# A change to a kernel

A Trainium2 kernel in raw Bass. Each change is traced through the code before it is run; then its result is given, and at the end why.

## The inputs

The reference program's inputs, by name, type and shape:

~~~text
x: float32 [64, 256, 256]
adj: float32 [256, 256]
L0_gnn_W1: float32 [256, 512]
L0_gnn_W2: float32 [512, 1024]
L0_gnn_W3: float32 [1024, 256]
L1_gnn_W1: float32 [256, 128]
L1_gnn_b1: float32 [128]
L1_gnn_W2: float32 [128, 256]
L1_gnn_b2: float32 [256]
~~~

## The kernel

This version passes the check below. Parts that the changes do not touch are left out, as marked.

~~~python
from contextlib import ExitStack
import concourse.bass as bass
from concourse import mybir
F32 = mybir.dt.float32
ALU = mybir.AluOpType
ACT = mybir.ActivationFunctionType
AX = mybir.AxisListType
P = 128
N = 256
NB = N // P
LAST = N - 2
C0 = 16
KS = 20
ROUNDS = 2
REFINE = 2
UNROLL = 15
LN_EPS = 1e-5
HOUSE = 12
TURN = 4 * UNROLL + 4
STURM0 = TURN * ((N - 1) // UNROLL) + 5
STURM = STURM0 + 4
VTURN = 3 * UNROLL + 4
S_UNITS = 8
CONSTS = 14
SLOTS2 = 8
STEPS = 18
LEVELS = 4
NEAR = 1e-12
DEFLATE = 0.45 * 8 * 2.0 ** -24 / 2 ** 0.5
def gnn_spectral_kernel(nc, x, adj, g_w1, g_w2, g_w3, s_w1, s_b1, s_w2, s_b2, out):
    B = x.shape[0]
    F = x.shape[2]
    H1 = g_w1.shape[1]
    H2 = g_w2.shape[1]
    HS = s_w1.shape[1]
    FB, H1B, H2B = F // P, H1 // P, H2 // P
    xrows = x.rearrange("n (b p) f -> n p b f", p=P)
    outrows = out.rearrange("n (b p) f -> n p b f", p=P)
    x1_dram = nc.dram_tensor("x1_dram", (B, N, F), F32, kind="Internal").ap()
    x1rows = x1_dram.rearrange("n (b p) f -> n p b f", p=P)
    with ExitStack() as ctx:
        def sb(name, shape):
            return ctx.enter_context(nc.sbuf_tensor(name, shape, F32))
        def pb(name, shape):
            return ctx.enter_context(nc.psum_tensor(name, shape, F32))
        def sem(name):
            return ctx.enter_context(nc.semaphore(name))
        ones = sb("ones", [P, P])
        ident = sb("ident", [P, NB, N])
        below = sb("below", [P, NB, N])
        cut = sb("cut", [P, KS])
        cut0 = sb("cut0", [P, C0])
        points0 = sb("points0", [P, C0])
        cnt0 = sb("cnt0", [P, C0])
        found0 = sb("found0", [P, NB, 4])
        index = sb("index", [P, NB])
        w1 = sb("w1", [P, FB, H1])
        w2 = sb("w2", [P, H1B, H2])
        w3 = sb("w3", [P, H2B, F])
        v1 = sb("v1", [P, FB, HS])
        v2 = sb("v2", [P, F])
        c1 = sb("c1", [P, 1])
        c2 = sb("c2", [P, F])
        mhalf = sb("mhalf", [P, NB])
        coef = sb("coef", [P, 4, NB])
        tiny = sb("tiny", [P, 1])
        pad = sb("pad", [P, N])
        guard = sb("guard", [P, 2 * NB])
        adj_sb = sb("adj_sb", [P, NB, N])
        adjT = sb("adjT", [P, NB, N])
        weightT = sb("weightT", [P, NB, N])
        A = sb("A", [P, NB, N])
        tmp = sb("tmp", [P, NB, N])
        QT = sb("QT", [P, NB, N])
        prod = sb("prod", [P, NB, N])
        small = sb("small", [P, 16, NB])
        xe = sb("xe", [P, NB, 2])
        u = sb("u", [P, NB])
        un = sb("un", [P, NB])
        pn = sb("pn", [P, NB])
        w = sb("w", [P, NB])
        sc = sb("sc", [P, 12])
        Eb = sb("Eb", [P, N])
        Db = sb("Db", [P, N])
        ne2 = sb("ne2", [P, N])
        Eabs = sb("Eabs", [P, N])
        points = sb("points", [P, NB, KS])
        piv = sb("piv", [P, UNROLL + 1, NB * KS])
        negs = sb("negs", [P, UNROLL, NB * KS])
        nec = sb("nec", [P, UNROLL])
        pinv = sb("pinv", [P, NB * KS])
        cnt = sb("cnt", [P, NB * KS])
        below_j = sb("below_j", [P, NB, KS])
        found = sb("found", [P, NB])
        lo = sb("lo", [P, NB])
        step = sb("step", [P, 1])
        lam = sb("lam", [P, NB])
        ext = sb("ext", [P, 8])
        Y = sb("Y", [P, N, NB])
        qc = sb("qc", [P, UNROLL + 1, 2 * NB])
        rc = sb("rc", [P, UNROLL, 2 * NB])
        nefc = sb("nefc", [P, UNROLL, 2 * NB])
        NEfb = sb("NEfb", [P, N, 2 * NB])
        Qfb = sb("Qfb", [P, N, 2 * NB])
        Rfb = sb("Rfb", [P, N, 2 * NB])
        gam = sb("gam", [P, N, NB])
        gmin = sb("gmin", [P, NB])
        hot = sb("hot", [P, NB, N])
        mul_up = sb("mul_up", [P, NB, N])
        mul_dn = sb("mul_dn", [P, NB, N])
        up = sb("up", [P, NB, N])
        dn = sb("dn", [P, NB, N])
        Z = sb("Z", [P, NB, N])
        Zsq = sb("Zsq", [P, NB, N])
        nrm = sb("nrm", [P, 6, NB])
        lev = sb("lev", [P, 6, NB, 16])
        sgn = sb("sgn", [P, 4, NB])
        thr = sb("thr", [P, 2])
        T = sb("T", [P, NB, N])
        R = sb("R", [P, NB, N])
        E = sb("E", [P, NB, N])
        delta = sb("delta", [P, NB, N])
        winv = sb("winv", [P, NB, N])
        lamrow = sb("lamrow", [P, N])
        Zt = sb("Zt", [P, NB, N])
        U = sb("U", [P, NB, N])
        UT = sb("UT", [P, NB, N])
        xl = sb("xl", [P, 2, NB, F])
        xr = sb("xr", [P, 2, NB, F])
        xin = sb("xin", [P, SLOTS2, NB, F])
        h = sb("h", [P, 2, NB, F])
        h2 = sb("h2", [P, 4, NB, F])
        stat = sb("stat", [P, 2, 6, NB])
        aggT = sb("aggT", [P, 2, FB, N])
        hid = sb("hid", [P, 2, NB, H1])
        agg2T = sb("agg2T", [P, 2, H1B, N])
        hid2T = sb("hid2T", [P, 2, H2B, N])
        g3 = sb("g3", [P, 2, NB, F])
        res = sb("res", [P, 2, NB, F])
        bn = sb("bn", [P, 2, NB, 6])
        mv = sb("mv", [P, 2, NB, 2])
        rs = sb("rs", [P, 2, 4, NB])
        specT = sb("specT", [P, 2, FB, N])
        sh = sb("sh", [P, 2, N])
        so = sb("so", [P, 2, NB, F])
        ps = [pb(f"ps{i}", [P, 512]) for i in range(8)]
        p_sc, p_p, p_u, p_g = ps[0], ps[1], ps[2], ps[3]
        ring = ps[4:8]
        p2 = [ps[0:4], ps[4:8]]
        load_adj, load_w = sem("load_adj"), sem("load_w")
        load_xl = [sem(f"load_xl{i}") for i in range(2)]
        load_xr = [sem(f"load_xr{i}") for i in range(2)]
        load_x1 = [sem(f"load_x1_{i}") for i in range(SLOTS2)]
        consts, transposed, deg_ready, deg_root = sem("consts"), sem("transposed"), sem("deg_ready"), sem("deg_root")
        dis_ready, dis_rows, qt_init, setup_v = sem("dis_ready"), sem("dis_rows"), sem("qt_init"), sem("setup_v")
        col_ready, dots, root, house_v = sem("col_ready"), sem("dots"), sem("root"), sem("house_v")
        u_ready, pcol, prow, urow = sem("u_ready"), sem("pcol"), sem("prow"), sem("urow")
        pn_ready, kappa, grow, qprod, qt_done = sem("pn_ready"), sem("kappa"), sem("grow"), sem("qprod"), sem("qt_done")
        un_ready = sem("un_ready")
        diag_ready, diag_rows, tri_v, sturm_v, vec_v = sem("diag_ready"), sem("diag_rows"), sem("tri_v"), sem("sturm_v"), sem("vec_v")
        lam_ready, lam_top, z_root_in, z_root = sem("lam_ready"), sem("lam_top"), sem("z_root_in"), sem("z_root")
        z_ready, z_turned, zt_ready, u_made, u_saved, ut_saved = (
            sem("z_ready"), sem("z_turned"), sem("zt_ready"), sem("u_made"), sem("u_saved"), sem("ut_saved"))
        ln_sum, ln_mean, ln_sq, ln_p, h_ready = sem("ln_sum"), sem("ln_mean"), sem("ln_sq"), sem("ln_p"), sem("h_ready")
        cnt_ready, cnt_rows = sem("cnt_ready"), sem("cnt_rows")
        gram, tz_ready, e_ready, ze_ready = sem("gram"), sem("tz_ready"), sem("e_ready"), sem("ze_ready")
        w_ready, ln2_p, s_evac = sem("w_ready"), sem("ln2_p"), sem("s_evac")
        unit, evac, x1_ready, x1_saved = sem("unit"), sem("evac"), sem("x1_ready"), sem("x1_saved")
        ln2_v, h2_ready = sem("ln2_v"), sem("h2_ready")
        s_unit, s_agg, s_hid, s_out, fin_ready, stored = (
            sem("s_unit"), sem("s_agg"), sem("s_hid"), sem("s_out"), sem("fin_ready"), sem("stored"))
        LN_AT = (3, 10)
        FROM_ONE = (qprod, house_v, sturm_v, vec_v, evac, x1_ready, s_unit, s_out, fin_ready)
        primer = sb("primer", [P, len(FROM_ONE)])
        block = ctx.enter_context(nc.Block())
        def blocks(k0):
            return range(1 if k0 + 1 >= P else 0, NB)
        WITH_STEPS = LAST // STEPS
        GROUPS = [(0, 3), (3, 6), (6, 8), (8, 11), (11, WITH_STEPS)]
        TAIL = range(STEPS * WITH_STEPS, LAST)
        PAIRS = B // 2
        REFINE_AT, REFINE_EVERY, TURN_AT, VECTORS_AT = 14, 4, 56, 60
        FIRST_ROUND = WITH_STEPS + 4
        UNITS = [(s, j, q) for s, parts in
                 (("agg", 1), ("hid", NB), ("agg2", H1B // 2), ("hid2", H2B // 2), ("g3", 1), ("res", 1))
                 for j in range(2) for q in range(parts)]
        NU = len(UNITS)
        AT = {n: i for i, n in enumerate(UNITS)}
        SIZE = {"agg": 4, "hid": 4, "agg2": 4, "hid2": 8, "g3": 16, "res": 4}
        PARTS = {"agg": 1, "hid": 1, "agg2": 1, "hid2": 2, "g3": 4, "res": 1}
        FRAGS = [(i, p, PARTS[st]) for i, (st, _, _) in enumerate(UNITS) for p in range(PARTS[st])]
        SLOTS = (4, 1, 3)
        WORK = [(i, m, SIZE[st] // (2 if st == "hid" else SIZE[st])) for i, (st, _, _) in enumerate(UNITS)
                for m in range(2 if st == "hid" else SIZE[st])]
        BESIDE = [[[] for _ in SLOTS] for _ in range(STEPS)]
# ... lines 196 to 203 left out
        def completed(slot):
            return [i for i, m in slot if m == (2 if UNITS[i][0] == "hid" else SIZE[UNITS[i][0]]) - 1]
        @block.sync
        def _(sp):
# ... lines 208 to 213 left out
            def load(dst, sems, pair):
                for j in range(2):
                    sp.dma_start(dst[:, j, :, :], xrows[bass.ds(2 * pair + j, 1), :, :, :]
                                 .rearrange("o p b f -> p (o b) f")).then_inc(sems[j], 16)
            def save_pair(pair):
                sp.wait_ge(x1_ready, 2 * pair + 3)
                for j in range(2):
                    sp.dma_start(x1rows[bass.ds(2 * pair + j, 1), :, :, :].rearrange("o p b f -> p (o b) f"),
                                 xr[:, j, :, :]).then_inc(x1_saved, 16)
                sp.wait_ge(x1_saved, 32 * pair + 32)
# ... lines 224 to 234 left out
            def load_one(b, slot):
                sp.dma_start(xin[:, slot, :, :], x1rows[bass.ds(b, 1), :, :, :]
                             .rearrange("o p b f -> p (o b) f")).then_inc(load_x1[slot], 16)
            def store_one(b, slot):
                sp.wait_ge(fin_ready, b + 2)
                sp.dma_start(outrows[bass.ds(b, 1), :, :, :].rearrange("o p b f -> p (o b) f"),
                             xin[:, slot, :, :]).then_inc(stored, 16)
                sp.wait_ge(stored, 16 * b + 16)
# ... lines 243 to 252 left out
        def _(pool):
            pool.memset(ones[:, :], 1.0).then_inc(consts, 1)
            pool.memset(below[:, :, :], 1.0).then_inc(consts, 1)
            pool.memset(ident[:, :, :], 0.0).then_inc(consts, 1)
            pool.memset(mhalf[:, :], -0.5).then_inc(consts, 1)
# ... lines 258 to 263 left out
            pool.affine_select(out=ident[:, :, :], in_=ident[:, :, :], compare_op=ALU.not_equal, fill=1.0, base=0,
                               pattern=[[P, NB], [-1, N]], channel_multiplier=1).then_inc(consts, 1)
            pool.affine_select(out=below[:, :, :], in_=below[:, :, :], compare_op=ALU.is_gt, fill=0.0, base=0,
                               pattern=[[P, NB], [-1, N]], channel_multiplier=1).then_inc(consts, 1)
            pool.iota(cut[:, :], pattern=[[1, KS]], base=1, channel_multiplier=0,
# ... lines 269 to 273 left out
            pool.wait_ge(consts, CONSTS)
            pool.tensor_copy(QT[:, :, :], ident[:, :, :]).then_inc(qt_done, 1)
            def add_product(k, b0):
                pool.wait_ge(qprod, k + 2)
                pool.wait_ge(qt_done, k + 1)
                pool.tensor_tensor(QT[:, b0:NB, :], QT[:, b0:NB, :], prod[:, b0:NB, :], ALU.add).then_inc(qt_done, 1)
            def ln_minus_mean(pair, j):
                st = stat[:, j, :, :]
                n = 2 * pair + j
                pool.wait_ge(ln_sum, n + 1)
                pool.tensor_tensor(st[:, 1, :], st[:, 0, :], coef[:, 0, :], ALU.mult).then_inc(ln_mean, 1)
            def ln_scale(pair, j):
                st = stat[:, j, :, :]
                n = 2 * pair + j
                pool.wait_ge(ln_sq, n + 1)
                pool.tensor_tensor(st[:, 3, :], st[:, 2, :], coef[:, 1, :], ALU.mult).then_inc(ln_p, 1)
                pool.wait_ge(ln_p, 4 * n + 1)
                pool.tensor_tensor(st[:, 3, :], st[:, 3, :], coef[:, 2, :], ALU.add).then_inc(ln_p, 1)
                pool.wait_ge(ln_p, 4 * n + 2)
                pool.tensor_tensor(st[:, 4, :], st[:, 3, :], mhalf[:, :], ALU.pow).then_inc(ln_p, 1)
                pool.wait_ge(ln_p, 4 * n + 3)
                pool.tensor_tensor(st[:, 5, :], st[:, 1, :], st[:, 4, :], ALU.mult).then_inc(ln_p, 1)
            def add_x(pair, j):
                pool.wait_ge(load_xr[j], 16 * pair + 16)
                pool.wait_ge(evac, NU * pair + AT["res", j, 0] + 2)
                pool.tensor_tensor(xr[:, j, :, :], xr[:, j, :, :], res[:, j, :, :], ALU.add).then_inc(x1_ready, 1)
# ... lines 300 to 322 left out
            def ln2_scalars(pair, s):
                b = 2 * pair + s
                pool.wait_ge(ln2_v, 4 * NB * pair + 4 * NB)
                pool.tensor_tensor(rs[:, s, 0, :], mv[:, s, :, 1], coef[:, 2, :], ALU.add).then_inc(ln2_p, 1)
                pool.wait_ge(ln2_p, 4 * b + 1)
                pool.tensor_tensor(rs[:, s, 1, :], rs[:, s, 0, :], mhalf[:, :], ALU.pow).then_inc(ln2_p, 1)
                pool.wait_ge(ln2_p, 4 * b + 2)
                pool.tensor_tensor(rs[:, s, 2, :], mv[:, s, :, 0], rs[:, s, 1, :], ALU.mult).then_inc(ln2_p, 1)
                pool.wait_ge(ln2_p, 4 * b + 3)
                pool.tensor_tensor(rs[:, s, 3, :], rs[:, s, 2, :], coef[:, 3, :], ALU.mult).then_inc(ln2_p, 1)
# ... lines 333 to 336 left out
        def _(act):
            act.wait_ge(deg_ready, 1)
            act.activation(small[:, 3, :], small[:, 2, :], ACT.Sqrt).then_inc(deg_root, 1)
            def step_root(k):
                act.wait_ge(dots, k + 1)
                act.activation(sc[:, 0:1], p_sc[:, 0:1], ACT.Sqrt, bias=tiny[:, 0:1]).then_inc(root, 1)
            def step_product(k, bl):
                act.wait_ge(grow, k + 1)
                act.wait_ge(un_ready, k + 1)
                act.wait_ge(qt_done, k + 1)
                for b in bl:
                    ins = act.activation(prod[:, b, :], p_g[:, 0:N], ACT.Copy, scale=un[:, b:b + 1])
                ins.then_inc(qprod, 1)
            def ln_sums(pair, j):
                act.wait_ge(load_xl[j], 16 * pair + 16)
                for b in range(NB):
                    ins = act.activation(h[:, j, b, :], xl[:, j, b, :], ACT.Copy, accum_out=stat[:, j, 0, b:b + 1])
                ins.then_inc(ln_sum, 1)
            def ln_squares(pair, j):
                act.wait_ge(ln_mean, 2 * pair + j + 1)
                for b in range(NB):
                    ins = act.activation(h[:, j, b, :], xl[:, j, b, :], ACT.Square,
                                         bias=stat[:, j, 1, b:b + 1], accum_out=stat[:, j, 2, b:b + 1])
                ins.then_inc(ln_sq, 1)
            def ln_apply(pair, j):
                act.wait_ge(ln_p, 4 * (2 * pair + j) + 4)
                for b in range(NB):
                    ins = act.activation(h[:, j, b, :], xl[:, j, b, :], ACT.Relu,
                                         bias=stat[:, j, 5, b:b + 1], scale=stat[:, j, 4, b:b + 1])
                ins.then_inc(h_ready, 1)
            LN = (ln_sums, ln_squares, ln_apply)
            def evacuate(pair, i):
                stage, j, q = UNITS[i]
                dst = {"agg": lambda: aggT[:, j, :, :], "hid": lambda: hid[:, j, q:q + 1, :],
                       "agg2": lambda: agg2T[:, j, 2 * q:2 * q + 2, :],
                       "hid2": lambda: hid2T[:, j, 2 * q:2 * q + 2, :],
                       "g3": lambda: g3[:, j, :, :], "res": lambda: res[:, j, :, :]}[stage]()
                act.wait_ge(unit, NU * pair + i + 1)
                if stage == "res":
                    act.wait_ge(x1_ready, 2 * pair + j + 1)
                act.activation(dst.rearrange("p a n -> p (a n)"), ring[i % 4][:, :],
                               ACT.Relu if stage in ("hid", "hid2") else ACT.Copy).then_inc(evac, 1)
# ... lines 379 to 381 left out
            for first, last in GROUPS:
                with act.Fori(first, last) as t:
                    for s in range(STEPS):
                        k = STEPS * t + s
                        step_root(k)
                        for i in completed(BESIDE[s - 1][2]) if s else []:
                            evacuate(t, i)
                        for j, at in enumerate(LN_AT):
                            if 0 <= s - at < 6 and (s - at) % 2 == 0:
                                LN[(s - at) // 2](t + 1, j)
                        for i in completed(BESIDE[s][0]) + completed(BESIDE[s][1]):
                            evacuate(t, i)
# ... lines 394 to 399 left out
            def pair_body(pair, more):
                for i in range(NU):
                    evacuate(pair, i)
                    for j in range(2):
                        if more and AT["hid2", j, 0] <= i < AT["hid2", j, 0] + len(LN):
                            LN[i - AT["hid2", j, 0]](pair + 1, j)
# ... lines 406 to 411 left out
            def normalise(pair, slot):
                for j in range(2):
                    act.wait_ge(ln2_p, 4 * (2 * pair + j) + 4)
                    for r in range(NB):
                        ins = act.activation(h2[:, (slot + j) % 4, r, :], xin[:, slot + j, r, :], ACT.Relu,
                                             bias=rs[:, j, 3, r:r + 1], scale=rs[:, j, 1, r:r + 1])
                    ins.then_inc(h2_ready, 1)
            def second(pair, q, more):
                for j in range(2):
                    act.wait_ge(s_unit, S_UNITS * pair + 2 + j)
                    act.activation(specT[:, j, :, :].rearrange("p a n -> p (a n)"), p2[j][0][:, :],
                                   ACT.Copy).then_inc(s_evac, 1)
                for j in range(2):
                    act.wait_ge(s_unit, S_UNITS * pair + 4 + j)
                    act.activation(sh[:, j, :], p2[j][1][:, 0:N], ACT.Relu, bias=c1[:, 0:1]).then_inc(s_evac, 1)
                if more:
                    normalise(pair + 1, 2 * ((q + 1) % (SLOTS2 // 2)))
# ... lines 429 to 435 left out
        def _(dve):
            count = [0]
            def link(ins):
                count[0] += 1
                ins.then_inc(setup_v, 1)
                dve.wait_ge(setup_v, count[0])
            def flat(t):
                return t[:, :, :].rearrange("p b n -> p (b n)")
            link(dve.memset(tiny[:, :], 1e-30))
            dve.memset(xe[:, :, :], 0.0).then_inc(setup_v, 1)
            dve.memset(u[:, :], 0.0).then_inc(setup_v, 1)
            dve.memset(un[:, :], 0.0).then_inc(setup_v, 1)
            count[0] += 3
            dve.wait_ge(transposed, 1)
            dve.wait_ge(load_adj, 16)
            dve.wait_ge(consts, CONSTS)
            link(dve.tensor_copy(adjT[:, :, :].rearrange("p b n -> p (b n)"), ps[7][:, :]))
            dve.tensor_tensor(weightT[:, :, :], adjT[:, :, :], adjT[:, :, :], ALU.mult).then_inc(w_ready, 1)
            link(dve.tensor_tensor(A[:, :, :], adj_sb[:, :, :], ident[:, :, :], ALU.mult))
            link(dve.tensor_reduce(small[:, 0, :], A[:, :, :], AX.X, ALU.add))
            link(dve.tensor_tensor(tmp[:, :, :], adjT[:, :, :], adj_sb[:, :, :], ALU.add))
            link(dve.tensor_reduce(small[:, 1, :], tmp[:, :, :], AX.X, ALU.add))
            link(dve.tensor_tensor(small[:, 1, :], small[:, 1, :], small[:, 0, :], ALU.subtract))
            dve.tensor_scalar(small[:, 2, :], small[:, 1, :], 1e-30, None, ALU.max).then_inc(deg_ready, 1)
            dve.wait_ge(deg_root, 1)
            link(dve.reciprocal(small[:, 4, :], small[:, 3, :]))
            link(dve.tensor_tensor(small[:, 5, :], small[:, 4, :], small[:, 4, :], ALU.mult))
            link(dve.tensor_tensor(small[:, 5, :], small[:, 5, :], small[:, 2, :], ALU.mult))
            link(dve.tensor_scalar(small[:, 5, :], small[:, 5, :], -0.5, 1.5, ALU.mult, ALU.add))
            link(dve.tensor_tensor(small[:, 4, :], small[:, 4, :], small[:, 5, :], ALU.mult))
            link(dve.tensor_scalar(small[:, 6, :], small[:, 1, :], 0.0, None, ALU.is_gt))
            dve.tensor_tensor(small[:, 7, :], small[:, 4, :], small[:, 6, :], ALU.mult).then_inc(dis_ready, 1)
            dve.wait_ge(dis_ready, 1)
            link(dve.tensor_scalar(small[:, 8, :], small[:, 7, :], -0.5, None, ALU.mult))
            link(dve.tensor_tensor(small[:, 9, :], small[:, 7, :], small[:, 1, :], ALU.mult))
            link(dve.tensor_tensor(small[:, 9, :], small[:, 9, :], small[:, 7, :], ALU.mult))
            link(dve.tensor_scalar(small[:, 9, :], small[:, 9, :], -1.0, None, ALU.add))
            dve.wait_ge(dis_rows, 1)
            for b in range(NB):
                link(dve.scalar_tensor_tensor(tmp[:, b, :], tmp[:, b, :], small[:, 8, b:b + 1], p_p[:, 0:N],
                                              ALU.mult, ALU.mult))
                link(dve.scalar_tensor_tensor(A[:, b, :], ident[:, b, :], small[:, 9, b:b + 1], tmp[:, b, :],
                                              ALU.mult, ALU.add))
            link(dve.tensor_copy(xe[:, :, 1], ident[:, :, 1]))
            def householder(k, k0, bl):
                b0 = bl[0]
                def done(i):
                    dve.wait_ge(house_v, HOUSE * k + i + 1)
                def at(ins):
                    ins.then_inc(house_v, 1)
                dve.wait_ge(house_v, HOUSE * k + 1)
                dve.tensor_tensor(xe[:, b0:NB, 0], A[:, b0:NB, bass.ds(k, 1)].squeeze(2),
                                  below[:, b0:NB, bass.ds(k, 1)].squeeze(2), ALU.mult).then_inc(col_ready, 1)
                dve.wait_ge(root, k + 1)
                at(dve.reciprocal(sc[:, 2:3], sc[:, 0:1]))
                at(dve.tensor_scalar(sc[:, 1:2], p_sc[:, 1:2], 0.0, 0.5, ALU.is_lt, ALU.subtract))
                done(1)
                at(dve.scalar_tensor_tensor(sc[:, 3:4], p_sc[:, 0:1], sc[:, 2:3], sc[:, 0:1], ALU.mult, ALU.add))
                done(3)
                at(dve.tensor_tensor(sc[:, 4:5], sc[:, 3:4], sc[:, 1:2], ALU.mult))
                done(4)
                dve.scalar_tensor_tensor(u[:, b0:NB], xe[:, b0:NB, 1], sc[:, 4:5], xe[:, b0:NB, 0],
                                         ALU.mult, ALU.subtract).then_inc(u_ready, 1)
                at(dve.tensor_scalar(sc[:, 5:6], p_sc[:, 1:2], sc[:, 4:5], sc[:, 4:5], ALU.subtract, ALU.mult))
                done(5)
                at(dve.reciprocal(sc[:, 6:7], sc[:, 5:6]))
                done(6)
                dve.wait_ge(pcol, k + 1)
                dve.tensor_scalar(pn[:, b0:NB], p_u[:, N + b0:N + NB], sc[:, 6:7], None,
                                  ALU.mult).then_inc(pn_ready, 1)
                dve.wait_ge(qprod, k + 1)
                dve.wait_ge(u_ready, k + 1)
                dve.tensor_scalar(un[:, b0:NB], u[:, b0:NB], sc[:, 6:7], None, ALU.mult).then_inc(un_ready, 1)
                at(dve.tensor_copy(xe[:, b0:NB, 1], ident[:, b0:NB, bass.ds(k + 2, 1)].squeeze(2)))
                at(dve.tensor_copy(Eb[:, bass.ds(k, 1)], sc[:, 4:5]))
                dve.wait_ge(prow, k + 1)
                for b in bl:
                    ins = dve.scalar_tensor_tensor(A[:, b, k0:N], p_p[:, k0:N], u[:, b:b + 1], A[:, b, k0:N],
                                                   ALU.mult, ALU.add)
                at(ins)
                dve.wait_ge(kappa, k + 1)
                at(dve.tensor_tensor(sc[:, 7:8], p_sc[:, 4:5], sc[:, 6:7], ALU.mult))
                done(10)
                dve.wait_ge(pn_ready, k + 1)
                at(dve.scalar_tensor_tensor(w[:, b0:NB], u[:, b0:NB], sc[:, 7:8], pn[:, b0:NB],
                                            ALU.mult, ALU.add))
                done(11)
                dve.wait_ge(urow, k + 1)
                for b in bl:
                    ins = dve.scalar_tensor_tensor(A[:, b, k0:N], p_u[:, k0:N], w[:, b:b + 1], A[:, b, k0:N],
                                                   ALU.mult, ALU.add)
                at(ins)
            for first, last in GROUPS:
                with dve.Fori(first, last) as t:
                    for s in range(STEPS):
                        householder(STEPS * t + s, STEPS * first, blocks(STEPS * first))
            for k in TAIL:
                householder(k, k, range(NB - 1, NB))
            dve.wait_ge(house_v, HOUSE * LAST + 1)
            dve.tensor_tensor(tmp[:, :, :], A[:, :, :], ident[:, :, :], ALU.mult).then_inc(diag_ready, 1)
            dve.wait_ge(diag_rows, 1)
            link(dve.tensor_copy(Db[:, :], p_p[:, 0:N]))
            link(dve.tensor_copy(Eb[:, N - 2:N - 1], p_sc[:, 5:6]))
            link(dve.tensor_tensor(ne2[:, :], Eb[:, :], Eb[:, :], ALU.mult))
            link(dve.tensor_scalar(ne2[:, :], ne2[:, :], 1e-30, -1.0, ALU.max, ALU.mult))
            link(dve.tensor_scalar(Eabs[:, :], Eb[:, :], -1.0, None, ALU.mult))
            link(dve.tensor_tensor(Eabs[:, :], Eabs[:, :], Eb[:, :], ALU.max))
            link(dve.tensor_copy(pad[:, 0:N], Eabs[:, :]))
            link(dve.tensor_tensor(pad[:, 1:N], pad[:, 1:N], Eabs[:, 0:N - 1], ALU.add))
            link(dve.tensor_tensor(tmp[:, 0, :], Db[:, :], pad[:, :], ALU.subtract))
            link(dve.tensor_tensor(tmp[:, 1, :], Db[:, :], pad[:, :], ALU.add))
            link(dve.tensor_reduce(ext[:, 0:1], tmp[:, 0, :], AX.X, ALU.min))
            link(dve.tensor_reduce(ext[:, 1:2], tmp[:, 1, :], AX.X, ALU.max))
            link(dve.tensor_tensor(ext[:, 2:3], ext[:, 1:2], ext[:, 0:1], ALU.subtract))
            link(dve.tensor_scalar(ext[:, 3:4], ext[:, 2:3], 5e-4, 1e-6, ALU.mult, ALU.add))
            link(dve.tensor_tensor(ext[:, 4:5], ext[:, 0:1], ext[:, 3:4], ALU.subtract))
            for b in range(NB):
                link(dve.tensor_copy(lo[:, b:b + 1], ext[:, 4:5]))
            link(dve.scalar_tensor_tensor(step[:, :], ext[:, 3:4], 2.0, ext[:, 2:3], ALU.mult, ALU.add))
            def sturm_counts(base, pts, chains, width):
                W = chains * width
                def at(ins):
                    ins.then_inc(sturm_v, 1)
                dve.wait_ge(sturm_v, base)
                at(dve.tensor_scalar(piv[:, UNROLL, 0:W], pts, Db[:, 0:1], -1.0, ALU.subtract, ALU.mult))
                at(dve.memset(negs[:, :, 0:W], 0.0))
                dve.wait_ge(sturm_v, base + 2)
                at(dve.tensor_scalar(negs[:, 0, 0:W], piv[:, UNROLL, 0:W], 0.0, None, ALU.is_lt))
                with dve.Fori(0, (N - 1) // UNROLL) as g:
                    turn = base + 3 + TURN * g
                    dve.wait_ge(sturm_v, turn)
                    at(dve.tensor_scalar(nec[:, :], ne2[:, bass.ds(g * UNROLL, UNROLL)], 1.0, None, ALU.mult))
                    at(dve.tensor_copy(piv[:, 0, 0:W], piv[:, UNROLL, 0:W]))
                    dve.wait_ge(sturm_v, turn + 2)
                    at(dve.tensor_tensor(piv[:, 1:UNROLL + 1, 0:W],
                                         Db[:, bass.ds(g * UNROLL + 1, UNROLL)].unsqueeze(2)
                                         .to_broadcast([P, UNROLL, W]),
                                         pts.unsqueeze(1).to_broadcast([P, UNROLL, W]), ALU.subtract))
                    for c in range(UNROLL):
                        for a in range(chains):
# ... lines 576 to 585 left out
                    dve.wait_ge(sturm_v, turn + TURN - 1)
                    at(dve.scalar_tensor_tensor(negs[:, :, 0:W], piv[:, 1:UNROLL + 1, 0:W], 0.0, negs[:, :, 0:W],
                                                ALU.is_lt, ALU.add))
                dve.wait_ge(sturm_v, base + STURM0 - 2)
                at(dve.tensor_reduce(cnt[:, 0:W], negs[:, :, 0:W].rearrange("p i c -> p c i"), AX.X, ALU.add))
            link(dve.tensor_scalar(step[:, :], step[:, :], 1.0 / (P * C0 + 1), None, ALU.mult))
            dve.scalar_tensor_tensor(points0[:, :], cut0[:, :], step[:, 0:1], ext[:, 4:5].to_broadcast([P, C0]),
# ... lines 593 to 597 left out
            for q in range(4):
                for a in range(NB):
                    ins = dve.tensor_scalar(flat(tmp), ps[q][:, :], index[:, a:a + 1], None, ALU.is_le, ALU.add,
                                            accum_out=found0[:, a, q:q + 1])
                    link(ins)
            link(dve.tensor_reduce(found[:, :], found0[:, :, :], AX.X, ALU.add))
            link(dve.scalar_tensor_tensor(lo[:, :], found[:, :], step[:, 0:1], lo[:, :], ALU.mult, ALU.add))
            with dve.Fori(0, ROUNDS) as r:
                base = r * STURM + STURM0 + 1
                def done(i):
                    dve.wait_ge(sturm_v, base + i)
                def at(ins):
                    ins.then_inc(sturm_v, 1)
                done(0)
                dve.tensor_scalar(step[:, :], step[:, :], 1.0 / (KS + 1), None, ALU.mult).then_inc(sturm_v, 1)
                done(1)
                at(dve.scalar_tensor_tensor(points[:, :, :], cut[:, :].unsqueeze(1).to_broadcast([P, NB, KS]),
                                            step[:, 0:1], lo[:, :].unsqueeze(2).to_broadcast([P, NB, KS]),
                                            ALU.mult, ALU.add))
                sturm_counts(base + 2, points[:, :, :].rearrange("p a c -> p (a c)"), NB, KS)
                M = STURM0 + 1
                done(M)
                at(dve.tensor_tensor(below_j[:, :, :], cnt[:, 0:NB * KS].rearrange("p (a c) -> p a c", a=NB),
                                     index[:, :].unsqueeze(2).to_broadcast([P, NB, KS]), ALU.is_le))
                done(M + 1)
                at(dve.tensor_reduce(found[:, :], below_j[:, :, :], AX.X, ALU.add))
                done(M + 2)
                at(dve.scalar_tensor_tensor(lo[:, :], found[:, :], step[:, 0:1], lo[:, :], ALU.mult, ALU.add))
            dve.wait_ge(sturm_v, STURM * ROUNDS + STURM0 + 1)
            dve.scalar_tensor_tensor(lam[:, :], step[:, 0:1].to_broadcast([P, NB]), 0.5, lo[:, :],
                                     ALU.mult, ALU.add).then_inc(lam_ready, 1)
            dve.wait_ge(lam_ready, 1)
            lam_all = lam[:, :].unsqueeze(1).to_broadcast([P, N, NB])
            link(dve.tensor_tensor(Y[:, :, :], Db[:, :].unsqueeze(2).to_broadcast([P, N, NB]), lam_all, ALU.subtract))
            link(dve.tensor_copy(Qfb[:, :, 0:NB], Y[:, :, :]))
            link(dve.tensor_copy(Qfb[:, :, NB:2 * NB], Y[:, ::-1, :]))
# ... lines 634 to 636 left out
            with dve.Fori(0, (N - 1) // UNROLL) as g:
                turn = VTURN * g + 1
                dve.wait_ge(vec_v, turn)
                dve.tensor_scalar(qc[:, :, :], Qfb[:, bass.ds(g * UNROLL, UNROLL + 1), :], 1.0, None,
                                  ALU.mult).then_inc(vec_v, 1)
                dve.tensor_scalar(nefc[:, :, :], NEfb[:, bass.ds(g * UNROLL, UNROLL), :], 1.0, None,
                                  ALU.mult).then_inc(vec_v, 1)
                for c in range(UNROLL):
                    def done(j):
                        dve.wait_ge(vec_v, turn + 2 + 3 * c + j)
                    done(0)
                    dve.reciprocal(rc[:, c, :], qc[:, c, :]).then_inc(vec_v, 1)
                    done(1)
                    dve.scalar_tensor_tensor(guard[:, :], rc[:, c, :], 1e20, nefc[:, c, :],
                                             ALU.min, ALU.mult).then_inc(vec_v, 1)
                    done(2)
                    dve.tensor_tensor(qc[:, c + 1, :], qc[:, c + 1, :], guard[:, :], ALU.add).then_inc(vec_v, 1)
                dve.wait_ge(vec_v, turn + VTURN - 2)
                dve.tensor_scalar(Qfb[:, bass.ds(g * UNROLL + 1, UNROLL), :], qc[:, 1:UNROLL + 1, :], 1.0, None,
                                  ALU.mult).then_inc(vec_v, 1)
                dve.tensor_scalar(Rfb[:, bass.ds(g * UNROLL, UNROLL), :], rc[:, :, :], 1e20, None,
                                  ALU.min).then_inc(vec_v, 1)
            dve.wait_ge(vec_v, VTURN * ((N - 1) // UNROLL) + 1)
            link(dve.tensor_tensor(gam[:, :, :], Qfb[:, :, 0:NB], Y[:, :, :], ALU.subtract))
            link(dve.tensor_tensor(gam[:, :, :], gam[:, :, :], Qfb[:, ::-1, NB:2 * NB], ALU.add))
            link(dve.tensor_tensor(gam[:, :, :], gam[:, :, :], gam[:, :, :], ALU.mult))
# ... lines 663 to 674 left out
            link(dve.tensor_tensor(Z[:, :, :], up[:, :, :], dn[:, :, :], ALU.add))
            link(dve.tensor_tensor(Z[:, :, :], Z[:, :, :], hot[:, :, :], ALU.subtract))
            link(dve.tensor_tensor(Zsq[:, :, :], Z[:, :, :], Z[:, :, :], ALU.mult))
            dve.tensor_reduce(nrm[:, 0, :], Zsq[:, :, :], AX.X, ALU.add).then_inc(z_root_in, 1)
# ... lines 679 to 691 left out
            for b in range(NB):
                link(dve.tensor_scalar(delta[:, b, :], lamrow[:, :], lam[:, b:b + 1], None, ALU.subtract))
            link(dve.tensor_tensor(tmp[:, :, :], delta[:, :, :], delta[:, :, :], ALU.mult))
            link(dve.tensor_scalar(tmp[:, :, :], tmp[:, :, :], NEAR, None, ALU.add))
# ... lines 696 to 700 left out
            for n in range(REFINE):
                dve.wait_ge(gram, 2 * n + 1)
                link(dve.tensor_copy(flat(up), ps[2][:, :]))
                dve.tensor_tensor(flat(R), flat(ident), ps[1][:, :], ALU.subtract).then_inc(tz_ready, 1)
                dve.wait_ge(tz_ready, n + 1)
                for b in range(NB):
# ... lines 707 to 718 left out
            for level in range(LEVELS, -1, -1):
# ... lines 720 to 744 left out
                link(dve.tensor_scalar(sgn[:, 0, :], sgn[:, 0, :], -1.0, thr[:, 0:1], ALU.mult, ALU.is_gt))
                link(dve.tensor_tensor(sgn[:, 2, :], sgn[:, 2, :], sgn[:, 3, :], ALU.subtract))
                link(dve.tensor_tensor(sgn[:, 2, :], sgn[:, 2, :], sgn[:, 0, :], ALU.mult))
                link(dve.tensor_tensor(sgn[:, 3, :], sgn[:, 3, :], sgn[:, 2, :], ALU.add))
# ... lines 749 to 756 left out
            def statistics(j, slot, turn):
                dve.wait_ge(load_x1[slot], 16 * turn + 16)
                for r in range(NB):
                    dve.bn_stats(bn[:, j, r, :], xin[:, slot, r, :]).then_inc(ln2_v, 1)
            def aggregate(j):
                for r in range(NB):
                    dve.bn_aggr(mv[:, j, r, :], bn[:, j, r, :]).then_inc(ln2_v, 1)
            def add_bias(pair, j):
                dve.wait_ge(s_unit, S_UNITS * pair + 6 + j)
                dve.tensor_tensor(so[:, j, :, :], p2[j][2][:, :].rearrange("p (a n) -> p a n", a=NB),
                                  c2[:, :].unsqueeze(1).to_broadcast([P, NB, F]), ALU.add).then_inc(s_out, 1)
            def add_x1(pair, j, slot):
                dve.wait_ge(s_unit, S_UNITS * pair + 8 + j)
                dve.tensor_tensor(xin[:, slot, :, :], p2[j][3][:, :].rearrange("p (a n) -> p a n", a=NB),
                                  xin[:, slot, :, :], ALU.add).then_inc(fin_ready, 1)
# ... lines 772 to 801 left out
        def _(pe):
# ... lines 803 to 808 left out
            ins.then_inc(transposed, 1)
            def spread(dst, col, rhs, bl):
                for b in bl:
                    ins = pe.matmul(dst, col(b).to_broadcast([P, P]), rhs(b), start=b == bl[0], stop=b == bl[-1])
                return ins
            def row(dst, col, bl):
                for b in bl:
                    ins = pe.transpose(dst[:, P * b:P * b + P], col(b).to_broadcast([P, P]), ident[:, 0, 0:P])
                return ins
            pe.wait_ge(dis_ready, 1)
            row(p_p, lambda b: small[:, 7, b:b + 1], range(NB)).then_inc(dis_rows, 1)
            def group(dst, terms):
                return [(dst, a, b, n == 0, n == len(terms) - 1) for n, (a, b) in enumerate(terms)]
# ... lines 822 to 835 left out
                                                for d in range(H1B)]) for c in range(2)], [])
                if stage == "g3":
                    return sum([group(half[m], [(hid2T[:, j, d, P * m:P * m + P], w3[:, d, :]) for d in range(H2B)])
                                for m in range(NB)], [])
                return sum([group(half[m], [(weightT[:, b, P * m:P * m + P], g3[:, j, b, :]) for b in range(NB)])
                            for m in range(NB)], [])
            BEFORE = {"hid": "agg", "agg2": "hid", "hid2": "agg2", "g3": "hid2", "res": "g3"}
            def unit_waits(pair, i):
                stage, j, _ = UNITS[i]
                if stage == "agg":
                    pe.wait_ge(h_ready, 2 * pair + j + 1)
                    pe.wait_ge(evac, NU * pair + 1)
                else:
                    need = max(n for n, (st, jj, _) in enumerate(UNITS) if st == BEFORE[stage] and jj == j)
                    pe.wait_ge(evac, NU * pair + max(need, i - 4) + 2)
            def work(pair, i, first, last):
                if first == 0:
                    unit_waits(pair, i)
                mms = unit_matmuls(i)
                for dst, a, b, start, stop in mms[first:last]:
                    ins = pe.matmul(dst, a, b, start=start, stop=stop)
                if last == len(mms):
                    ins.then_inc(unit, 1)
            def fragment(pair, f):
                i, part, parts = FRAGS[f]
                n = len(unit_matmuls(i)) // parts
                work(pair, i, n * part, n * part + n)
            def step_dots(k, bl):
                pe.wait_ge(col_ready, k + 1)
                spread(p_sc[:, 0:2], lambda b: xe[:, b, 0:1], lambda b: xe[:, b, :], bl).then_inc(dots, 1)
            def step_product(k, bl):
                pe.wait_ge(u_ready, k + 1)
                for m in bl:
                    for b in bl:
                        ins = pe.matmul(p_u[:, N + m:N + m + 1], A[:, b, P * m:P * m + P], u[:, b:b + 1],
                                        start=b == bl[0], stop=b == bl[-1])
                ins.then_inc(pcol, 1)
            def step_rows(k, bl):
                pe.wait_ge(pn_ready, k + 1)
                row(p_p, lambda b: pn[:, b:b + 1], bl).then_inc(prow, 1)
                spread(p_sc[:, 4:5], lambda b: pn[:, b:b + 1], lambda b: u[:, b:b + 1], bl).then_inc(kappa, 1)
                row(p_u, lambda b: u[:, b:b + 1], bl).then_inc(urow, 1)
                pe.wait_ge(qt_done, k + 1)
                spread(p_g[:, 0:N], lambda b: u[:, b:b + 1], lambda b: QT[:, b, :], bl).then_inc(grow, 1)
            pe.wait_ge(load_w, 16 * 7)
            pe.wait_ge(w_ready, 1)
            for first, last in GROUPS:
                bl = blocks(STEPS * first)
                with pe.Fori(first, last) as t:
                    for s in range(STEPS):
                        k = STEPS * t + s
                        step_dots(k, bl)
                        for i, m in BESIDE[s][0]:
                            work(t, i, m, m + 1)
                        step_product(k, bl)
                        for i, m in BESIDE[s][1]:
                            work(t, i, m, m + 1)
                        step_rows(k, bl)
                        for i, m in BESIDE[s][2]:
                            work(t, i, m, m + 1)
            for k in TAIL:
                step_dots(k, range(NB - 1, NB))
                step_product(k, range(NB - 1, NB))
                step_rows(k, range(NB - 1, NB))
            pe.wait_ge(diag_ready, 1)
            for b in range(NB):
                pe.matmul(p_p[:, 0:N], ones[:, :], tmp[:, b, :], start=b == 0, stop=b == NB - 1)
            pe.matmul(p_sc[:, 5:6], A[:, NB - 1, N - 2:N - 1].to_broadcast([P, P]), ident[:, NB - 1, N - 1:N],
                      start=True, stop=True).then_inc(diag_rows, 1)
            with pe.Fori(WITH_STEPS, FIRST_ROUND) as t:
                for f in range(len(FRAGS)):
                    fragment(t, f)
            pe.wait_ge(cnt_ready, 1)
            for c in range(C0):
                ins = pe.transpose(ps[c // 4][:, P * (c % 4):P * (c % 4) + P], cnt0[:, c:c + 1].to_broadcast([P, P]),
                                   ident[:, 0, 0:P])
            ins.then_inc(cnt_rows, 1)
            with pe.Fori(FIRST_ROUND, PAIRS - 2) as t:
                for f in range(len(FRAGS)):
                    fragment(t, f)
            def product(bank, lhs, rhs):
                for m in range(NB):
                    for b in range(NB):
                        ins = pe.matmul(bank[:, N * m:N * m + N], lhs[:, b, P * m:P * m + P], rhs[:, b, :],
                                        start=b == 0, stop=b == NB - 1)
                return ins
            def eigenvalue_row():
                pe.wait_ge(lam_ready, 1)
                row(ps[3], lambda b: lam[:, b:b + 1], range(NB)).then_inc(lam_top, 1)
            def turn_z(n):
                pe.wait_ge(z_ready, n + 1)
                for b in range(NB):
                    for c in range(NB):
                        ins = pe.transpose(ps[0][:, N * c + P * b:N * c + P * b + P], Z[:, b, P * c:P * c + P],
                                           ident[:, 0, 0:P])
                ins.then_inc(z_turned, 1)
            def gram_and_tz(n):
                pe.wait_ge(zt_ready, n + 1)
                product(ps[1], Zt, Zt)
                product(ps[2], T, Zt).then_inc(gram, 1)
            def ztz(n):
                pe.wait_ge(tz_ready, n + 1)
                product(ps[0], Zt, up).then_inc(gram, 1)
            def correction(n):
                pe.wait_ge(e_ready, n + 1)
                product(ps[1], Z, E)
                product(ps[2], E, Z).then_inc(ze_ready, 1)
            def eigenvectors(_):
                pe.wait_ge(zt_ready, REFINE + 2)
                pe.wait_ge(qt_done, LAST + 1)
                product(ps[1], QT, Zt)
                product(ps[2], Zt, QT).then_inc(u_made, 1)
            eigenvalue_row()
            between = [(turn_z, 0)] + [(part, n) for n in range(REFINE) for part in (gram_and_tz, ztz, correction)]
            BETWEEN = dict(zip(range(REFINE_AT, 2 * len(FRAGS), REFINE_EVERY), between))
# ... lines 951 to 958 left out
            def run(mms):
                for dst, a, b, start, stop in mms:
                    ins = pe.matmul(dst, a, b, start=start, stop=stop)
                return ins
# ... lines 963 to 984 left out
_INS = ["x", "adj", "L0_gnn_W1", "L0_gnn_W2", "L0_gnn_W3", "L1_gnn_W1", "L1_gnn_b1", "L1_gnn_W2", "L1_gnn_b2"]
_OUTS = [((64, 256, 256), "float32")]
def kernel(**inputs):
# ... lines 988 to 993 left out
    for name in _INS:
        a = _np.ascontiguousarray(inputs[name])
        arrays[f"in_{name}_dram"] = a
        args.append(nc.dram_tensor(f"in_{name}_dram", a.shape, _mybir.dt.from_np(a.dtype), kind="ExternalInput").ap())
    for i, (shape, dtype) in enumerate(_OUTS):
        dt = _mybir.dt.from_np(_np.dtype(dtype))
        args.append(nc.dram_tensor(f"out_{i}_dram", shape, dt, kind="ExternalOutput").ap())
# ... lines 1001 to 1004 left out
~~~

## The check

Each version is built for the chip and then run in the instruction-level simulator with its race detector on. The run must end, and the outputs must be finite and agree with the reference within bounds. A version can fail by a data race, a semaphore race, a deadlock, NaN or inf, wrong values, a read of memory that it has not written, or a refusal by the build. The simulator fills memory that was never written with NaN and refuses most reads of bytes that still belong to an earlier tile. The race detector takes semaphore waits and drains, with what follows from them, as order. Queue order serves between TensorE's matmuls and transposes, except in the row-tile case below; on another engine it does not order a compute instruction's write after an earlier compute instruction's read, whatever the distance. It also counts as data races, when nothing orders them, two engines on one PSUM bank and 32-partition quadrant, reads included; two matmuls from different row tiles of one tiling mode into one bank and quadrant; and two Pool instructions in which different Q7 cores both read or both write the same 16 partitions, the cores being counted from each operand's start partition. A wait on an engine's compute instruction covers its earlier compute instructions. Most reads of SBUF or PSUM bytes last written under another tensor's name are refused, padding included.

## Change 1, to the kernel above

~~~diff
--- before.py
+++ after.py
@@ -15,7 +15,7 @@
 REFINE = 2
 UNROLL = 15
 LN_EPS = 1e-5
-HOUSE = 12
+HOUSE = 17
 TURN = 4 * UNROLL + 4
 STURM0 = TURN * ((N - 1) // UNROLL) + 5
 STURM = STURM0 + 4
@@ -79,6 +79,8 @@
         un = sb("un", [P, NB])
         pn = sb("pn", [P, NB])
         w = sb("w", [P, NB])
+        col = sb("col", [P, NB])
+        dotted = sb("dotted", [P, N])
         sc = sb("sc", [P, 12])
         Eb = sb("Eb", [P, N])
         Db = sb("Db", [P, N])
@@ -155,7 +157,7 @@
         dis_ready, dis_rows, qt_init, setup_v = sem("dis_ready"), sem("dis_rows"), sem("qt_init"), sem("setup_v")
         col_ready, dots, root, house_v = sem("col_ready"), sem("dots"), sem("root"), sem("house_v")
         u_ready, pcol, prow, urow = sem("u_ready"), sem("pcol"), sem("prow"), sem("urow")
-        pn_ready, kappa, grow, qprod, qt_done = sem("pn_ready"), sem("kappa"), sem("grow"), sem("qprod"), sem("qt_done")
+        pn_ready, grow, qprod, qt_done = sem("pn_ready"), sem("grow"), sem("qprod"), sem("qt_done")
         un_ready = sem("un_ready")
         diag_ready, diag_rows, tri_v, sturm_v, vec_v = sem("diag_ready"), sem("diag_rows"), sem("tri_v"), sem("sturm_v"), sem("vec_v")
         lam_ready, lam_top, z_root_in, z_root = sem("lam_ready"), sem("lam_top"), sem("z_root_in"), sem("z_root")
@@ -483,9 +485,6 @@
                     dve.wait_ge(house_v, HOUSE * k + i + 1)
                 def at(ins):
                     ins.then_inc(house_v, 1)
-                dve.wait_ge(house_v, HOUSE * k + 1)
-                dve.tensor_tensor(xe[:, b0:NB, 0], A[:, b0:NB, bass.ds(k, 1)].squeeze(2),
-                                  below[:, b0:NB, bass.ds(k, 1)].squeeze(2), ALU.mult).then_inc(col_ready, 1)
                 dve.wait_ge(root, k + 1)
                 at(dve.reciprocal(sc[:, 2:3], sc[:, 0:1]))
                 at(dve.tensor_scalar(sc[:, 1:2], p_sc[:, 1:2], 0.0, 0.5, ALU.is_lt, ALU.subtract))
@@ -508,23 +507,39 @@
                 dve.tensor_scalar(un[:, b0:NB], u[:, b0:NB], sc[:, 6:7], None, ALU.mult).then_inc(un_ready, 1)
                 at(dve.tensor_copy(xe[:, b0:NB, 1], ident[:, b0:NB, bass.ds(k + 2, 1)].squeeze(2)))
                 at(dve.tensor_copy(Eb[:, bass.ds(k, 1)], sc[:, 4:5]))
+                dve.wait_ge(urow, k + 1)
+                at(dve.tensor_copy(sc[:, 8:9], p_u[:, bass.ds(k + 1, 1)]))
                 dve.wait_ge(prow, k + 1)
+                at(dve.tensor_copy(sc[:, 9:10], p_p[:, bass.ds(k + 1, 1)]))
+                at(dve.scalar_tensor_tensor(dotted[:, k0:N], p_p[:, k0:N], 1.0, p_u[:, k0:N], ALU.mult, ALU.mult,
+                                            accum_out=sc[:, 10:11]))
+                done(10)
+                at(dve.scalar_tensor_tensor(col[:, b0:NB], u[:, b0:NB], sc[:, 9:10],
+                                            A[:, b0:NB, bass.ds(k + 1, 1)].squeeze(2), ALU.mult, ALU.add))
+                done(11)
+                at(dve.tensor_tensor(sc[:, 7:8], sc[:, 10:11], sc[:, 6:7], ALU.mult))
+                done(13)
+                dve.wait_ge(pn_ready, k + 1)
+                at(dve.scalar_tensor_tensor(w[:, b0:NB], u[:, b0:NB], sc[:, 7:8], pn[:, b0:NB],
+                                            ALU.mult, ALU.add))
+                done(14)
+                at(dve.scalar_tensor_tensor(col[:, b0:NB], w[:, b0:NB], sc[:, 8:9], col[:, b0:NB],
+                                            ALU.mult, ALU.add))
+                done(15)
+                dve.tensor_tensor(xe[:, b0:NB, 0], col[:, b0:NB],
+                                  below[:, b0:NB, bass.ds(k + 1, 1)].squeeze(2), ALU.mult).then_inc(col_ready, 1)
                 for b in bl:
                     ins = dve.scalar_tensor_tensor(A[:, b, k0:N], p_p[:, k0:N], u[:, b:b + 1], A[:, b, k0:N],
                                                    ALU.mult, ALU.add)
                 at(ins)
-                dve.wait_ge(kappa, k + 1)
-                at(dve.tensor_tensor(sc[:, 7:8], p_sc[:, 4:5], sc[:, 6:7], ALU.mult))
-                done(10)
-                dve.wait_ge(pn_ready, k + 1)
-                at(dve.scalar_tensor_tensor(w[:, b0:NB], u[:, b0:NB], sc[:, 7:8], pn[:, b0:NB],
-                                            ALU.mult, ALU.add))
-                done(11)
-                dve.wait_ge(urow, k + 1)
+                done(16)
                 for b in bl:
                     ins = dve.scalar_tensor_tensor(A[:, b, k0:N], p_u[:, k0:N], w[:, b:b + 1], A[:, b, k0:N],
                                                    ALU.mult, ALU.add)
                 at(ins)
+            dve.wait_ge(house_v, 1)
+            link(dve.tensor_copy(col[:, :], A[:, :, 0]))
+            dve.tensor_tensor(xe[:, :, 0], col[:, :], below[:, :, 0], ALU.mult).then_inc(col_ready, 1)
             for first, last in GROUPS:
                 with dve.Fori(first, last) as t:
                     for s in range(STEPS):
@@ -870,11 +885,10 @@
                         ins = pe.matmul(p_u[:, N + m:N + m + 1], A[:, b, P * m:P * m + P], u[:, b:b + 1],
                                         start=b == bl[0], stop=b == bl[-1])
                 ins.then_inc(pcol, 1)
+                row(p_u, lambda b: u[:, b:b + 1], bl).then_inc(urow, 1)
             def step_rows(k, bl):
                 pe.wait_ge(pn_ready, k + 1)
                 row(p_p, lambda b: pn[:, b:b + 1], bl).then_inc(prow, 1)
-                spread(p_sc[:, 4:5], lambda b: pn[:, b:b + 1], lambda b: u[:, b:b + 1], bl).then_inc(kappa, 1)
-                row(p_u, lambda b: u[:, b:b + 1], bl).then_inc(urow, 1)
                 pe.wait_ge(qt_done, k + 1)
                 spread(p_g[:, 0:N], lambda b: u[:, b:b + 1], lambda b: QT[:, b, :], bl).then_inc(grow, 1)
             pe.wait_ge(load_w, 16 * 7)
~~~

### Trace

1. The diff, hunk by hunk.
 - `HOUSE` goes from 12 to 17.
 - New SBUF buffers: `col` [P, 2] and `dotted` [P, 256].
 - Semaphore `kappa` is removed.
 - `householder` loses its opening `xe[:, b0:NB, 0]` write with the `col_ready` increment.
 - After `Eb`, it gains reads of `p_u` and `p_p` at column k+1, a dot product of both rows with `accum_out=sc[:, 10:11]`, the early next column `col`, `w`, and the `xe` write for step k+1. The two updates of `A` then follow. A seed for step 0 precedes the loops.
 - On TensorE, `row(p_u, ...)` with `urow` moves into `step_product`, directly after `pcol`. The `kappa` spread is removed.

2. Does `HOUSE = 17` match? The `at` calls are: `sc2` 1, `sc1` 2, `sc3` 3, `sc4` 4, `sc5` 5, `sc6` 6, `xe1` 7, `Eb` 8, `sc8` 9, `sc9` 10, `dotted` 11, `col` 12, `sc7` 13, `w` 14, second `col` 15, first `A` 16, second `A` 17. The semaphore starts from one (`FROM_ONE`), so `done(i)` waits for i increments within step k. Step 0 ends at 18, step 127 at 17*128+1 = 2177, and step 253 at 17*254+1 = 4319, which is exactly what `HOUSE * LAST + 1` asks for. The count holds.

3. Are the new reads on VectorE covered?
 - `done(10)` covers `sc9` for the first `col`, and `done(11)` covers `sc10` before `sc7`.
 - `done(13)` covers `sc7` before `w`, `done(14)` covers `w` and the earlier `col` before the second `col`, and `done(15)` covers that before `xe`.
 - `done(16)` separates the two `A` updates. The `A` column read by the first `col` was last written as increment 17 of the previous step, below the awaited 17k+11.
 - `sc8` is increment 9 and is covered.
 The chain is ordered.

4. Who writes `xe` for step 0, and does the column count agree? `link(dve.tensor_copy(col[:, :], A[:, :, 0]))` waits for itself, then `xe` takes the product with `below[:, :, 0]` and raises `col_ready` to 1. `step_dots(0)` waits for 1. Step k raises it to k+2, which `step_dots(k+1)` awaits. Step 253 reads column 254 and raises it to 255; nobody printed waits for that, and it is in bounds. Overwriting `xe` at step k follows `root` at k+1, which followed `dots`, so TensorE has read it.

5. Do the block ranges allow column k+1? Groups start at k0 = 0, 54, 108, 144, 198. From 144 on `bl` is block 1 only, and `k+1` is at least 145, inside the transposed columns. At k = 143 the blocks are both, and the next step reads only block 1 of `xe`. In the tail, k = 252 and 253 use block 1. The mathematics agrees: `u` is zero at rows up to k, so a dot over `k0:N` loses nothing.

6. Does the earlier `step_dots(k+1)` disturb `p_sc`? VectorE's reads of `p_sc` at step k feed `sc1`, `sc3` and `sc5`, all before the `col_ready` increment and covered by `done`. The ScalarE read is ordered by `root`. It closes. `step_product(k+1)` reads the updated `A` only after `u_ready` k+2; that increment comes from an instruction later than both updates of `A`, so they are covered.

7. Does the moved transpose meet another access to `p_u`, which is `ps[2]`? TensorE at step k now runs:
 `ins.then_inc(pcol, 1)`
 `row(p_u, lambda b: u[:, b:b + 1], bl).then_inc(urow, 1)`
 There is no wait between them. VectorE runs:
 `dve.wait_ge(pcol, k + 1)`
 `dve.tensor_scalar(pn[:, b0:NB], p_u[:, N + b0:N + NB], sc[:, 6:7], None, ...)`
 At k = 0, `pcol` reaches 1 when the last of four matmuls completes. VectorE may then read columns 256 to 257 of `ps[2]`, across all four quadrants. TensorE meanwhile writes columns 0 to 127 and 128 to 255 of the same 2 KiB bank (512 fp32) over all four quadrants. Columns differ, but bank and quadrant coincide.

8. Could some other wait order that pair? The `pn` read waits for `pcol`, not `urow`; the first `urow` wait comes after `un`, `xe1` and `Eb`. In the other direction TensorE waits for `pn_ready` only at the head of `step_rows`, after the moved transposes. `u_ready` precedes both sides. In the earlier code the same `row(p_u, ...)` stood after `pe.wait_ge(pn_ready, k + 1)`, and that placement kept the bank to one engine. The move loses it. At k = 127 both transposes are exposed; at k = 253 the single block 1 transpose is exposed. The Trainium skill's page "PSUM — Partial Sum Buffer" says that a TensorE write and a VectorE read on one bank and quadrant collide even at disjoint columns, with no arbitration.

9. Is each new operand legal? The `dotted` instruction takes `p_p[:, k0:N]` and `p_u[:, k0:N]` as its two tensor inputs, both in PSUM (`ps[1]` and `ps[2]`). The same page states that a VectorE instruction may take at most one tensor input from PSUM, and that the second is read as zeros with no error. On the chip `sc10` would be 0, so `w` would lack its `kappa` term and the similarity transform would be wrong. Whether the builder refuses this form is not shown. The other additions take at most one PSUM tensor each and write SBUF in fp32.

10. Remaining places: `p_p` read after `prow` meets no later TensorE write until `pn_ready` of the next step, which follows all its readers. `col` is written before it is read, and `dotted` is only written. Growth of 1032 bytes per partition is small, and the shapes depend partly on inputs, so no sum is formed.

11. Weighing: two faults stand. The unordered transpose against the `pn` read in `ps[2]` is present at every step from k = 0, rests on printed waits alone, and precedes the dot product in each step. The double PSUM input would give wrong numbers, or a refusal if the builder tests for it, which would come earlier. The forecast is a data race on a PSUM bank, with the refusal as the main alternative.

Verdict before the run: it fails with a data race (chance of passing: 3 in 100).

### Result

The version was refused by the build.

~~~text
AssertionError: scalar_tensor_tensor: in0 and in1 cannot both be in PSUM; an instruction reads at most one non-scalar input from PSUM (copy one to SBUF first)
  line 1015, in kernel: gnn_spectral_kernel(nc, *args)
  line 437, in gnn_spectral_kernel: @block.vector
  line 546, in _: householder(STEPS * t + s, STEPS * first, blocks(STEPS * first))
  line 514, in householder: at(dve.scalar_tensor_tensor(dotted[:, k0:N], p_p[:, k0:N], 1.0, p_u[:, k0:N], ALU.mult, ALU.mult,
~~~

## Trying a fix

Step 9 found this: line 514 of the message is the `dotted` call, whose in0 is `p_p[:, k0:N]` and in1 `p_u[:, k0:N]`, both PSUM. One row must be copied to SBUF first. The `ps[2]` collision of steps 7 and 8 remains, so the `pn` read must also await `urow`.

~~~diff
--- before.py
+++ after.py
@@ -501,4 +501,5 @@
                 done(6)
                 dve.wait_ge(pcol, k + 1)
+                dve.wait_ge(urow, k + 1)
                 dve.tensor_scalar(pn[:, b0:NB], p_u[:, N + b0:N + NB], sc[:, 6:7], None,
                                   ALU.mult).then_inc(pn_ready, 1)
@@ -508,9 +509,10 @@
                 at(dve.tensor_copy(xe[:, b0:NB, 1], ident[:, b0:NB, bass.ds(k + 2, 1)].squeeze(2)))
                 at(dve.tensor_copy(Eb[:, bass.ds(k, 1)], sc[:, 4:5]))
-                dve.wait_ge(urow, k + 1)
+                dve.tensor_copy(dotted[:, k0:N], p_u[:, k0:N])
                 at(dve.tensor_copy(sc[:, 8:9], p_u[:, bass.ds(k + 1, 1)]))
                 dve.wait_ge(prow, k + 1)
                 at(dve.tensor_copy(sc[:, 9:10], p_p[:, bass.ds(k + 1, 1)]))
-                at(dve.scalar_tensor_tensor(dotted[:, k0:N], p_p[:, k0:N], 1.0, p_u[:, k0:N], ALU.mult, ALU.mult,
+                done(9)
+                at(dve.scalar_tensor_tensor(dotted[:, k0:N], p_p[:, k0:N], 1.0, dotted[:, k0:N], ALU.mult, ALU.mult,
                                             accum_out=sc[:, 10:11]))
                 done(10)
~~~

The product now has one PSUM input. The copy into `dotted` precedes the `sc8` increment, number 9, so `done(9)` covers it and `HOUSE` stays 17. Waiting for `urow` before `pn` keeps TensorE and VectorE apart in `ps[2]`, and TensorE reaches `urow` without needing `pn`, so no deadlock arises. The remaining risk is whether `accum_out` of this instruction sums the products as intended, and orderings in left-out lines. A pass is likely. Chance of passing: 80 in 100.

The patched version passed the check.

The pass confirms both parts together, including that `accum_out` gives values within bounds; it was not run on a chip. No run tested the `urow` wait alone. The patch cures both faults, giving up the transposes' overlap with the `pn` read; the `pcol` wait is now redundant. "the `pn` read must also await `urow`" is too strong: transposes after `pn_ready`, as before the change, would also serve.

## Why change 1 failed

The deciding rule is that a VectorE instruction takes at most one tensor input from PSUM; the Trainium skill's "PSUM — Partial Sum Buffer" gives it. Before the change the `kappa` product ran on TensorE, whose operands `pn` and `u` lie in SBUF, and each VectorE instruction printed in `householder` took at most one tensor from PSUM.

On a chip. The build refuses this version, so no program exists and nothing reaches a chip.

The trace in hindsight. Step 9 found the line and the rule, but then said "Whether the builder refuses this form is not shown". Step 11 then ranked the race first. The check lists a refusal by the build as a failure, and the two PSUM inputs break a hardware rule that step 9 had already cited. Operand placement is known while the code is traced, so such a refusal comes before any race is looked for. Step 11 noted that order yet left the refusal as an alternative.

The race of steps 7 and 8 is a separate fault by the printed lines. The refusal hid it: the failing version never ran, so no run reported it. In the patched version the wait for `urow` stands before the `pn` read.

To carry over. When a change gives a VectorE instruction two tensor inputs, as when a reduction moves there from TensorE, trace both to their memory; a `[P, 1]` pointer scalar does not count. If both are PSUM tensors, rank a build refusal ahead of any race in the same change.
